# A change to a kernel

A Trainium2 kernel in raw Bass. Each change is traced through the code before it is run; then its result is given, and at the end why.

## The inputs

From the reference program:

~~~python
kernel_name = 'mk_prb_d1_jaxref_r4_4b138d'
~~~

The reference program's inputs, by name, type and shape:

~~~text
L0_attn_x: float32 [2, 4096, 512]
L0_attn_qk_w: float32 [512, 512]
L0_attn_vg_w: float32 [1024, 512]
L0_attn_o_w: float32 [512, 512]
L0_attn_a_w: float32 [16, 512]
L0_attn_b_w: float32 [16, 512]
L0_attn_b_bias: float32 [16]
L0_attn_beta_bias: float32 [16]
L0_attn_A_log: float32 [16]
L0_attn_dt_bias: float32 [16]
L0_attn_q_conv_w: float32 [256, 1, 4]
L0_attn_k_conv_w: float32 [256, 1, 4]
L0_attn_v_conv_w: float32 [512, 1, 4]
L0_ffn_gate_up_packed: int32 [2816, 64]
L0_ffn_gate_up_scales: float16 [4, 2816]
L0_ffn_down_packed: int32 [512, 176]
L0_ffn_down_scales: float16 [11, 512]
~~~

## The kernel

This version passes the check below. Parts that the changes do not touch are left out, as marked.

~~~python
from contextlib import ExitStack
import numpy as np
import concourse.bass as bass
from concourse import mybir
F32 = mybir.dt.float32
F16 = mybir.dt.float16
BF16 = mybir.dt.bfloat16
I32 = mybir.dt.int32
ALU = mybir.AluOpType
ACT = mybir.ActivationFunctionType
AX = mybir.AxisListType
P = 128
NB = 2
C = 512
KB = C // P
H, DK, DV = 16, 16, 32
# ... lines 17 to 22 stand in the diff
NQKV = 8
TAPS = 4
# ... lines 25 to 27 left out
class Counts:
    def __init__(self, nc, ctx, per, credit):
        self.nc, self.ctx, self.per, self.credit = nc, ctx, per, credit
        self.sems, self.now, self.looked_back = {}, {}, set()
        self.apart = (nc.sync, nc.gpsimd)
# ... lines 33 to 36 left out
    def totals(self):
        per = {}
        for (name, where, _), k in self.now.items():
# ... lines 40 to 42 left out
class Pair:
    def __init__(self, cnt, base, off, where):
        self.cnt, self.base, self.off, self.where = cnt, base, off, where
# ... lines 46 to 52 left out
    def done(self, ins, name, n=1):
        ins.then_inc(self.cnt.sem(name), n)
        self.cnt.now[self.key(name)] = self.cnt.now.get(self.key(name), 0) + n
    def need(self, eng, name, k, back=0, apart=False):
        cnt = self.cnt
        if self.where == "prologue":
            eng.wait_ge(cnt.sem(name), k)
            return
        if back:
            cnt.looked_back.add(name)
        per = cnt.per.get(name, 1000)
        rest = (self.off - back) * per + k + (per if name in cnt.credit else 0)
        if cnt.per:
            assert k <= per and (rest >= 1 or isinstance(self.base, int)), (name, k, per, rest)
        if isinstance(self.base, int):
            eng.wait_ge(cnt.sem(name), max(self.base * per + rest, 1))
            return
        eng.wait_ge(cnt.sem(name), self.base * per + max(rest, 1))
        if apart or eng in cnt.apart:
            eng.sem_inc(cnt.sem("carrier"), 1)
    def own(self, eng, name, apart=False):
        self.need(eng, name, self.cnt.now[self.key(name)], apart=apart)
def build(nc, A, out, per, credit):
    NIT = A["x"].shape[1] // P
    scr_a = nc.dram_tensor("scr_a", (NB, NC, CH, H, CH), F32).ap()
    scr_t = nc.dram_tensor("scr_t", (NB, NC, H, CH, CH), F32).ap()
    with ExitStack() as ctx:
        cnt = Counts(nc, ctx, per, credit)
        def sb(name, shape, dt=F32):
            return ctx.enter_context(nc.sbuf_tensor(name, shape, dt))
        wqkv = sb("wqkv", [P, KB, NQKV * P])
# ... lines 84 to 86 left out
        wgu = sb("wgu", [P, KB, 2 * FI])
        wdn = sb("wdn", [P, FM, C])
        cw = sb("cw", [P, NQKV, TAPS])
        ident = sb("ident", [P, P])
        later = sb("later", [P, P])
        upto = sb("upto", [P, P])
# ... lines 93 to 99 stand in the diff
        bias = sb("bias", [P, 2, 2 * H])
        biasS = sb("biasS", [P, 2 * H])
        alog = sb("alog", [P, H])
        negA = sb("negA", [P, H])
        eps = sb("eps", [P, 4])
# ... lines 105 to 107 left out
        inner = sb("inner", [P, FM, NB * P])
        cin = inner[:, :, :].rearrange("p m t -> p (m t)")[:, 0:NQKV * NB * (P + TAPS - 1)].rearrange(
            "p (m b t) -> p m b t", m=NQKV, b=NB)
        halo = sb("halo", [P, NQKV, NB, TAPS - 1])
        qkv = sb("qkv", [P, NQKV, NB * P])
        R = sb("R", [P, NB, H, DV + DK])
        sq = sb("sq", [P, NB, C])
# ... lines 115 to 118 left out
        kt = sb("kt", [P, NB, H * DK])
        knq = sb("knq", [P, NHALF, 2, 2, P])
        kbT = sb("kbT", [P, NHALF, P])
        qtT = sb("qtT", [P, NB, NHALF, P])
# ... lines 123 to 136 stand in the diff
        zz = sb("zz", [P, NB, 2 * H])
        ee = sb("ee", [P, NB, 2 * H])
# ... lines 139 to 141 left out
        ex = sb("ex", [P, NB, 2 * H + NHALF * NC])
# ... lines 143 to 149 left out
        so = sb("so", [P, NB, H])
        ro = sb("ro", [P, NB, H])
        ys = sb("ys", [P, NB])
        yr = sb("yr", [P, NB])
        st = sb("st", [P, NB, 6])
# ... lines 155 to 166 stand in the diff
        for kb in range(KB):
            for q in range(4):
                dq.append((A["gup"][PW * kb:PW * (kb + 1), q * QC:(q + 1) * QC],
                           A["gus"][kb:kb + 1, q * QC:(q + 1) * QC], wgu[:, kb, q * QC:(q + 1) * QC], QC))
        for m in range(FM):
            dq.append((A["dnp"][PW * m:PW * (m + 1), :], A["dns"][m:m + 1, :], wdn[:, m, :], C))
        N_LOAD = 16
        block = ctx.enter_context(nc.Block())
        pro = Pair(cnt, 0, 0, "prologue")
        def run(eng, step):
            step(eng, None, Pair(cnt, 0, 0, "first"), True)
            with eng.Fori(0, NIT - 2) as it:
                t = Pair(cnt, it, 0, "loop")
                step(eng, t, t.next(), True)
            t = Pair(cnt, NIT - 2, 0, "peeled")
# ... lines 182 to 193 stand in the diff
                    n.done(eng.dma_start(xt[:, b, :], A["x"][b, bass.ds((n.number + 1) * P, P), :]), "xl", 16)
            if t:
# ... lines 196 to 201 left out
            n.need(eng, "outd", 16 * NB, back=1)
            for b in range(NB):
                n.done(eng.dma_start(obuf[:, b, :], A["x"][b, bass.ds(n.number * P, P), :]), "xr", 16)
            for b in range(NB):
# ... lines 206 to 208 left out
                for c in range(NC):
                    p0 = (b * NC + c) * H
                    n.done(eng.dma_start(la[p0:p0 + H, :, :], scr_a[b, c].rearrange("j h i -> h j i")), "Al", 16)
            n.need(eng, "T", 1)
# ... lines 213 to 223 stand in the diff
                             (upto[:, :], A["upto"]), (tri[:, :], A["tri"]),
                             (bdmask[:, :], A["bdmask"]), (inch[:, :], A["inch"]),
                             (par[:, :], A["par"]), (shift[:, :], A["shift"]),
                             (cw[:, :, :], A["cw"]),
                             (alog[:, :], A["alog"].broadcast_to([P, H])),
                             (bias[:, 0, :], A["bias1"].broadcast_to([P, 2 * H])),
                             (bias[:, 1, :], A["bias2"].broadcast_to([P, 2 * H])),
# ... lines 231 to 234 left out
                pro.done(eng.dma_start(dst, src), "c0", 16)
            for b in range(NB):
                pro.done(eng.dma_start(xt[:, b, :], A["x"][b, 0:P, :]), "pxl", 16)
            for i, (words, scales, _, w) in enumerate(dq):
                if i >= 2:
                    pro.need(eng, "dq", i - 1)
                for j in range(W):
                    pro.done(eng.dma_start(raw[i % 2][j:P:W, 0:w], words), f"dl{i % 2}", 16)
                pro.done(eng.dma_start(scl[i % 2][:, 0:w], scales.broadcast_to([P, w])), f"dl{i % 2}", 16)
            run(eng, sp_step)
        def pool_step(eng, t, n, more):
            if not n:
                return
            def masked_g(b):
                n.done(eng.tensor_tensor(gm[:, :, :], g[:, b, :].unsqueeze(2).broadcast_to([P, H, CH]),
                                         tri[:, :].unsqueeze(1).broadcast_to([P, H, CH]), ALU.mult), "gm")
            n.need(eng, "g", 1)
            n.need(eng, "S", NB * NC, back=1)
            masked_g(0)
            n.need(eng, "ow", NB, back=1)
            for b in range(NB):
                n.done(eng.tensor_copy(kqn[:, b, 0:H * DK].rearrange("p (h d) -> p h d", d=DK),
                                       g[:, b, :].unsqueeze(2).broadcast_to([P, H, DK])), "gx")
            n.need(eng, "L", 1)
# ... lines 259 to 265 stand in the diff
        @block.gpsimd
        def _(eng):
            for name in sorted(credit):
                eng.sem_inc(cnt.sem(name), per[name])
            pro.need(eng, "c0", 16 * N_LOAD)
            run(eng, pool_step)
        def rsqrt(eng, tile, out_, in_, bias_, name, scale=1.0):
            tile.done(eng.activation(out_, in_, ACT.Ln, bias=bias_, scale=scale), name)
            tile.own(eng, name)
            tile.done(eng.activation(out_, out_, ACT.Exp, scale=-0.5), name)
        def act_step(eng, t, n, more):
            def project(m):
                if not n:
                    return
                n.need(eng, "pj", m + 1)
                if m == 0:
                    n.need(eng, "yd", NB, back=1)
                n.done(eng.activation(cin[:, m, :, TAPS - 1:], PS[:, 4 + m % 2, 0:NB * P].rearrange(
                    "p (b t) -> p b t", b=NB), ACT.Copy), "pcp")
                n.own(eng, "pcp")
                if m == 0:
                    n.need(eng, "halo", 1)
                    n.need(eng, "vT", NB, back=1)
                n.done(eng.activation(qkv[:, m, :].rearrange("p (b t) -> p b t", b=NB), cin[:, m, :, 0:P],
                                      ACT.Copy, scale=cw[:, m, 0:1]), "tap0")
            def ffn(m):
                n.need(eng, "gu", m + 1)
                if m >= 2:
                    n.need(eng, "h", m - 1)
                else:
                    n.need(eng, "h", FM, back=1)
# ... lines 297 to 304 stand in the diff
                                          ACT.Copy), "Ycp")
                    t.done(eng.activation(u[b].rearrange("p (k h s) -> p k h s", k=2, h=HG), XW[:, :, :, 0:DV],
                                          ACT.Copy), "Xcp")
            if n:
                for b in range(NB):
                    n.need(eng, "xT", b + 1)
                    n.need(eng, "gu", FM, back=1)
                    n.done(eng.activation(xnT[:, :, b * P:(b + 1) * P],
                                          PS[:, 4 + b, :].rearrange("p (k t) -> p k t", k=KB), ACT.Copy), "xTcp")
            if t:
                for b in range(NB):
                    t.need(eng, "YT", b + 1)
                    t.need(eng, "ku", NB * NC, back=1)
                    t.done(eng.activation(YT[:, b, :, :].rearrange("p f t -> p (f t)"), PS[:, 6 + b, 0:NHALF * P],
                                          ACT.Copy), "YTcp")
            project(0)
            if n:
                n.need(eng, "zab", 1)
                n.done(eng.activation(ee[:, :, :], zz[:, :, :], ACT.Exp), "e1")
                n.own(eng, "e1")
                n.done(eng.activation(lnz[:, :, :], ee[:, :, 0:H], ACT.Ln, bias=1.0), "ln1")
# ... lines 326 to 342 stand in the diff
                return
            n.need(eng, "cum", NB)
            n.need(eng, "S", NB * NC, back=1)
            n.done(eng.activation(ex[:, :, :].rearrange("p b n -> p (b n)"), PS[:, 2, 0:NB * (2 * H + NHALF * NC)],
                                  ACT.Exp), "gexp")
# ... lines 348 to 354 stand in the diff
            n.need(eng, "go", 1)
            n.need(eng, "o2", NB, back=1)
# ... lines 357 to 359 left out
            n.need(eng, "cv", NQKV)
            n.done(eng.activation(qkv[:, 4:NQKV, :], qkv[:, 4:NQKV, :], ACT.Silu), "sil")
            for b in range(NB):
                n.need(eng, "qkT", b + 1)
                n.need(eng, "oT", b + 1, back=1)
# ... lines 365 to 377 stand in the diff
                    n.need(eng, "gram", b)
                else:
                    n.need(eng, "gram", NB, back=1)
                for e in range(2):
                    n.done(eng.activation(knq[:, :, e, :, :], PS[:, 6, :].rearrange("p (w f t) -> p f w t", w=2,
                                                                                    f=NHALF),
                                          ACT.Copy, scale=par[:, e:e + 1]), "kqcp")
                n.need(eng, "kbT", b + 1)
                n.done(eng.activation(kbT[:, :, :].rearrange("p f t -> p (f t)"), PS[:, 7, 0:NHALF * P], ACT.Copy),
                       "kbcp")
# ... lines 388 to 403 stand in the diff
                n.own(eng, "ysq")
                rsqrt(eng, n, yr[:, b:b + 1], ys[:, b:b + 1], eps[:, 2:3], "yr", scale=1.0 / C)
        @block.scalar
        def _(eng):
            pro.need(eng, "c0", 16 * N_LOAD)
            pro.done(eng.activation(negA[:, :], alog[:, :], ACT.Exp), "pA")
            pro.need(eng, "pmv", 1)
            rsqrt(eng, pro, rst[:, :], mv[:, :, 1], eps[:, 1:2], "prst")
            run(eng, act_step)
        def bc(ap, n):
            return ap.unsqueeze(len(ap.shape)).broadcast_to(list(ap.shape) + [n])
        def ln_stats(eng, tile, name):
            for b in range(NB):
                tile.done(eng.bn_stats(st[:, b, :], xt[:, b, :]), name + "st")
            tile.own(eng, name + "st", apart=True)
# ... lines 419 to 424 left out
        def dequantise(eng):
            for i, (_, _, dst, w) in enumerate(dq):
                pro.need(eng, f"dl{i % 2}", 16 * (W + 1) * (i // 2 + 1))
                def step(ins):
                    pro.done(ins, "dv")
                    pro.own(eng, "dv")
                nb, a, s, q = nib[:, 0:w], t_a[:, 0:w], t_s[:, 0:w], t_g[:, 0:w]
                step(eng.tensor_tensor(nb, raw[i % 2][:, 0:w], shift[:, 0:1].broadcast_to([P, w]),
                                       ALU.logical_shift_right))
                step(eng.tensor_scalar(nb, nb, 15, None, ALU.bitwise_and))
                step(eng.tensor_scalar(s, nb, 8.0, 8.0, ALU.is_ge, ALU.mult))
                step(eng.tensor_tensor(a, nb, s, ALU.subtract))
                step(eng.tensor_scalar(q, a, 4.0, 0.0, ALU.subtract, ALU.max))
                pro.done(eng.tensor_scalar(s, s, -0.125, 0.5, ALU.mult, ALU.add), "dv")
                step(eng.tensor_tensor(q, q, a, ALU.add))
                step(eng.tensor_scalar(a, a, 6.0, 0.0, ALU.subtract, ALU.max))
                step(eng.scalar_tensor_tensor(out=q, in0=a, scalar=2.0, in1=q, op0=ALU.mult, op1=ALU.add))
# ... lines 442 to 449 stand in the diff
                    return
                for k in range(1, TAPS):
                    for mm in (m, m + 1):
                        if k == 1:
                            n.need(eng, "tap0", mm + 1)
                        elif mm == m:
                            n.own(eng, "cva")
                        acc = qkv[:, mm, :].rearrange("p (b t) -> p b t", b=NB)
                        ins = eng.scalar_tensor_tensor(out=acc, in0=cin[:, mm, :, k:k + P], scalar=cw[:, mm, k:k + 1],
                                                       in1=acc, op0=ALU.mult, op1=ALU.add)
                        n.done(ins, "cv" if k == TAPS - 1 else "cva")
            def ffn(m):
                n.need(eng, "sg", m + 1)
                if m == 0:
                    n.own(eng, "halo2")
                n.done(eng.tensor_tensor(inner[:, m, :], sg[:, m % 2, :], PS[:, 4 + m % 2, NB * P:2 * NB * P],
# ... lines 466 to 485 stand in the diff
            if n:
                n.need(eng, "yd", NB, back=1)
                n.done(eng.tensor_copy(cin[:, :, :, 0:TAPS - 1], halo[:, :, :, :]), "halo")
                n.need(eng, "ab", 1)
                n.done(eng.tensor_tensor(z[:, :, :], PS[:, 6, 0:NB * 2 * H].rearrange("p (b n) -> p b n", b=NB),
                                         biasS[:, :].unsqueeze(1).broadcast_to([P, NB, 2 * H]), ALU.add), "z0")
                n.own(eng, "z0")
                n.done(eng.tensor_scalar(zz[:, :, :], z[:, :, :], -1.0, None, ALU.mult), "za")
                n.own(eng, "za")
# ... lines 495 to 498 left out
            if n:
# ... lines 500 to 508 left out
                n.own(eng, "g0")
                n.done(eng.tensor_scalar(g[:, :, :], g[:, :, :], G_FLOOR, None, ALU.max), "g")
                n.own(eng, "b0")
                n.done(eng.tensor_scalar(bet[:, :, :], bet[:, :, :], 2.0, None, ALU.mult), "b0")
            for c in range(1, NC):
# ... lines 514 to 519 left out
            if t:
                for b in range(NB):
                    t.need(eng, "sqo", b + 1)
                    t.done(eng.tensor_reduce(so[:, b, :], sq[:, b, :].rearrange("p (h v) -> p h v", v=DV), AX.X,
# ... lines 524 to 540 stand in the diff
                    t.done(eng.tensor_tensor(obuf[:, b, :], obuf[:, b, :], PS[:, b, :], ALU.add), "of")
            if not n:
                return
            for b in range(NB):
# ... lines 545 to 552 stand in the diff
            n.done(eng.tensor_copy(cn[:, :, H:], rr[:, :, H:]), "cf")
            n.done(eng.tensor_tensor(ckb[:, :, :], rr[:, :, H:], bet[:, :, :], ALU.mult), "cf")
            n.done(eng.tensor_tensor(ckg[:, :, :], rr[:, :, H:], ex[:, :, 0:H], ALU.mult), "cf")
            n.own(eng, "cf")
            n.done(eng.tensor_tensor(cqg[:, :, :], cn[:, :, 0:H], ex[:, :, 0:H], ALU.mult), "cf")
            n.done(eng.tensor_tensor(ckt[:, :, :], ckb[:, :, :], ex[:, :, H:2 * H], ALU.mult), "cf")
            n.own(eng, "cf")
            for b in range(NB):
# ... lines 561 to 567 stand in the diff
                put(kbq[:, b, 0:C // 2].rearrange("p (h d) -> p h d", d=DK), pq[:, H:, :], ckb[:, b, :])
# ... lines 569 to 575 stand in the diff
                n.need(eng, "kbT", b + 1)
                def heads(ap):
                    return ap.rearrange("p (f g e i) -> p g f (e i)", f=NHALF, g=4, e=2)
                Gq = PS[:, 0:4, 0:4 * CH].rearrange("p g (f n) -> p g f n", f=NHALF)
                Gk = PS[:, 0:4, 4 * CH:8 * CH].rearrange("p g (f n) -> p g f n", f=NHALF)
                Db = D[:, b, :, :].rearrange("p h i -> p (h i)")
# ... lines 582 to 589 stand in the diff
                w, r = j + 1, CH - 1 - j
                if j:
                    n.own(eng, "su")
                pr = lp[:, 0:r * w].rearrange("p (c i) -> p c i", c=w)
                n.done(eng.tensor_tensor(pr, la[:, j, j + 1:].unsqueeze(1).broadcast_to([P, w, r]),
                                         bc(lt[:, 0:w, j], r), ALU.mult), "su")
                n.own(eng, "su")
                tail = lt[:, 0:w, j + 1:]
                n.done(eng.tensor_tensor(tail, tail, pr, ALU.subtract), "T" if j == CH - 2 else "su")
                if j % 4 == 3 and nf < FM:
                    ffn(nf)
                    nf += 1
            while nf < FM:
                ffn(nf)
                nf += 1
            if more:
                n.need(eng, "xl", 16 * NB)
                ln_stats(eng, n, "mv")
# ... lines 608 to 615 stand in the diff
        def _(eng):
# ... lines 617 to 623 stand in the diff
            pro.own(eng, "pn")
            pro.done(eng.tensor_scalar(negm[:, :], tri[:, :], 1.0, 30000.0, ALU.subtract, ALU.mult), "pn")
            pro.need(eng, "pA", 1)
            pro.done(eng.tensor_scalar(negA[:, :], negA[:, :], -1.0, None, ALU.mult), "pn")
            pro.need(eng, "pxl", 16 * NB)
            ln_stats(eng, pro, "pmv")
# ... lines 630 to 635 stand in the diff
                    return
                if m < 2:
                    n.need(eng, "xTcp", NB)
                else:
                    n.need(eng, "pcp", m - 1)
                for kb in range(KB):
                    ins = eng.matmul(PS[:, 4 + m % 2, 0:NB * P], wqkv[:, kb, m * P:(m + 1) * P], xnT[:, kb, :],
                                     start=(kb == 0), stop=(kb == KB - 1))
                n.done(ins, "pj")
            def ffn(m):
                if m < 2:
                    n.need(eng, "pcp", NQKV)
                else:
                    n.need(eng, "h", m - 1)
                if n.where == "first" and m == 0:
                    pro.need(eng, "dq", 4 * KB)
                for w in range(2):
                    for kb in range(KB):
                        ins = eng.matmul(PS[:, 4 + m % 2, w * NB * P:(w + 1) * NB * P],
                                         wgu[:, kb, w * FI + m * P:w * FI + (m + 1) * P], xnT[:, kb, :],
# ... lines 656 to 670 stand in the diff
                    if n.where == "first":
                        pro.need(eng, "pxn", b + 1)
                    else:
                        n.need(eng, "xn", b + 1, back=1)
# ... lines 675 to 678 left out
            if t:
                for b in range(NB):
                    t.need(eng, "Ycp", b + 1)
                    for f in range(NHALF):
                        ins = eng.transpose(PS[:, 6 + b, f * P:(f + 1) * P], Y[:, b, f * P:(f + 1) * P], ident[:, :])
                    t.done(ins, "YT")
            if n:
                n.need(eng, "xTcp", NB)
                if t:
                    t.need(eng, "YTcp", 1)
# ... lines 689 to 693 left out
            project(0)
            for c in range(NC):
                s = slice(c * CH, (c + 1) * CH)
# ... lines 697 to 744 stand in the diff
                        ins = eng.matmul(PS[:, b, :], oT[b][:, kb, :], wo[:, kb, :], start=(kb == 0),
# ... lines 746 to 749 left out
            def log_decay(b):
                n.need(eng, "z0", 1)
# ... lines 752 to 754 left out
                n.done(eng.matmul(PS[:, 6 + b, :], identb[:, :], negm[:, :].unsqueeze(1).broadcast_to([P, H, CH]),
# ... lines 756 to 765 left out
            for b in range(NB):
# ... lines 767 to 769 left out
                for f in range(NHALF):
                    o2 = o + 2 * H + f * NC
                    ins = eng.matmul(PS[:, 2, o2:o2 + NC], kqn[:, b, f * P:(f + 1) * P], inch[:, :], start=True,
# ... lines 773 to 776 left out
            for b in range(NB):
                n.need(eng, "sil", 1)
                n.need(eng, "D", b + 1)
# ... lines 780 to 782 left out
            for b in range(NB):
                n.need(eng, "sil", 2)
                n.need(eng, "of", b + 1, back=1)
# ... lines 786 to 793 stand in the diff
                    n.need(eng, "kqcp", 2 * b)
# ... lines 795 to 797 left out
                n.done(ins, "kqT")
# ... lines 799 to 805 stand in the diff
                    n.need(eng, "vcp", NB, apart=True)
                    n.need(eng, "gs", NB, apart=True)
                else:
                    n.need(eng, "AP", b, apart=True)
                for f in range(NHALF):
                    for c in range(NC):
                        s = slice(c * CH, (c + 1) * CH)
                        for e in range(2):
                            for q in range(4):
                                r = slice(q * 32, (q + 1) * 32)
                                o = PS[s, q, 0:8 * CH].rearrange("p (w n i) -> p w n i", w=2, i=CH)[:, :, 2 * f + e, :]
# ... lines 817 to 829 stand in the diff
        @block.tensor
        def _(eng):
            pro.need(eng, "c0", 16 * N_LOAD)
            pro.need(eng, "pz", 6)
            pro.need(eng, "pn", 4)
            run(eng, pe_step)
    return cnt.totals()
def _constants():
    t = np.arange(P)
    same = (t[:, None] // CH) == (t[None, :] // CH)
    f = np.float32
    hd = t // DK
    return {
        "ident": np.eye(P, dtype=f),
# ... lines 844 to 850 stand in the diff
    }
def _layout(inp):
    a = {k: np.asarray(v) for k, v in inp.items()}
    x = a["L0_attn_x"]
    cwt = np.concatenate([a["L0_attn_q_conv_w"], a["L0_attn_k_conv_w"], a["L0_attn_v_conv_w"]])[:, 0, :]
    vg = a["L0_attn_vg_w"]
    z = np.zeros(H, np.float32)
    return {
        "x": x,
        "wqkv": np.concatenate([a["L0_attn_qk_w"], vg[:C]]).T,
        "wg": vg[C:].T,
        "wab": np.concatenate([a["L0_attn_a_w"], a["L0_attn_b_w"]]).T,
        "wo": a["L0_attn_o_w"].T,
        "cw": cwt.reshape(NQKV, P, TAPS).transpose(1, 0, 2),
        "alog": a["L0_attn_A_log"][None, :],
        "bias1": np.concatenate([a["L0_attn_dt_bias"], a["L0_attn_b_bias"]])[None, :],
# ... lines 867 to 887 left out
~~~

## The check

Each version is built for the chip and then run in the instruction-level simulator with its race detector on. The run must end, and the outputs must be finite and agree with the reference within bounds. A version can fail by a data race, a semaphore race, a deadlock, NaN or inf, wrong values, a read of memory that it has not written, or a refusal by the build. The simulator fills memory that was never written with NaN and refuses most reads of bytes that still belong to an earlier tile. The race detector takes semaphore waits and drains, with what follows from them, as order. Queue order serves between TensorE's matmuls and transposes, except in the row-tile case below; on another engine it does not order a compute instruction's write after an earlier compute instruction's read, whatever the distance. It also counts as data races, when nothing orders them, two engines on one PSUM bank and 32-partition quadrant, reads included; two matmuls from different row tiles of one tiling mode into one bank and quadrant; and two Pool instructions in which different Q7 cores both read or both write the same 16 partitions, the cores being counted from each operand's start partition. A wait on an engine's compute instruction covers its earlier compute instructions. Most reads of SBUF or PSUM bytes last written under another tensor's name are refused, padding included.

## Change 1, to the kernel above

~~~diff
--- before.py
+++ after.py
@@ -17,6 +17,8 @@
 HG = 8
 NHALF = H // HG
 CH = 32
+NR = 4
+PV = 2 * DV
 NC = P // CH
 FI = 1408
 FM = FI // P
@@ -93,7 +95,7 @@
         tri = sb("tri", [P, CH])
         negm = sb("negm", [P, CH], BF16)
         identb = sb("identb", [P, P], BF16)
-        bdmask = sb("bdmask", [P, HG * DV])
+        bdmask = sb("bdmask", [P, PV])
         inch = sb("inch", [P, NC])
         par = sb("par", [P, 2])
         shift = sb("shift", [P, 1], I32)
@@ -123,14 +125,15 @@
         work = sb("work", [P, C])
         gm = work[:, :].rearrange("p (h i) -> p h i", h=H)
         lp = work
-        tmp = work[:, :].rearrange("p (f n) -> p f n", f=NHALF)
+        tmp = work[:, 0:NHALF * PV].rearrange("p (f n) -> p f n", f=NHALF)
         D = sb("D", [P, NB, H, CH])
         la = sb("la", [P, CH, CH])
         lt = sb("lt", [P, CH, CH])
-        bd = sb("bd", [P, NB, H, P])
+        stage = sb("stage", [P, 5 * (FI // 2)])
+        tT = stage[:, 0:NB * H * CH].rearrange("p (b h i) -> p b h i", b=NB, h=H)
         Y = sb("Y", [P, NB, H * DK])
         YT = sb("YT", [P, NB, NHALF, P])
-        S = sb("S", [P, NB, NHALF, HG * DV])
+        S = sb("S", [P, NC, NB, NHALF, PV])
         gs = sb("gs", [P, NB, C])
         sg = sb("sg", [P, 2, NB * P])
         z = sb("z", [P, NB, 2 * H])
@@ -155,12 +158,16 @@
         mv = sb("mv", [P, NB, 2])
         rst = sb("rst", [P, NB])
         PS = ctx.enter_context(nc.psum_tensor("PS", [P, 8, 512], F32))
+        def paired(w, b):
+            o = (w * NB + b) * NHALF * PV
+            return PS[:, 0:NR, o:o + NHALF * PV].rearrange("p r (f n) -> p f r n", f=NHALF)
+        def by_pair(ap):
+            return ap.rearrange("p (f r n) -> p f r n", f=NHALF, r=NR)
         QC = FI // 2
-        bdf = bd[:, :, :, :].rearrange("p b h t -> p (b h t)")
-        raw = [bdf[:, i * QC:(i + 1) * QC].bitcast(I32) for i in range(2)]
-        nib = bdf[:, 2 * QC:3 * QC].bitcast(I32)
-        t_s = bdf[:, 3 * QC:4 * QC]
-        t_a = bdf[:, 4 * QC:5 * QC]
+        raw = [stage[:, i * QC:(i + 1) * QC].bitcast(I32) for i in range(2)]
+        nib = stage[:, 2 * QC:3 * QC].bitcast(I32)
+        t_s = stage[:, 3 * QC:4 * QC]
+        t_a = stage[:, 4 * QC:5 * QC]
         scl = [la[:, :, :].rearrange("p j i -> p (j i)").bitcast(F16)[:, i * QC:(i + 1) * QC] for i in range(2)]
         t_g = lt[:, :, :].rearrange("p j i -> p (j i)")[:, 0:QC]
         dq = []
@@ -182,12 +189,6 @@
             step(eng, t, t.next(), False)
             step(eng, Pair(cnt, NIT - 1, 0, "last"), None, False)
         def sp_step(eng, t, n, more):
-            if t:
-                for b in range(NB):
-                    t.need(eng, "X", b + 1)
-                    for c in range(NC):
-                        s = slice(c * CH, (c + 1) * CH)
-                        t.done(eng.dma_start(bd[s, b, :, s], D[s, b, :, :]), "Pbd", 16)
             if more:
                 n.need(eng, "xT", NB)
                 for b in range(NB):
@@ -213,11 +214,11 @@
             n.done(eng.dma_start(scr_t[:, :, :, :, :].rearrange("b c h j i -> (b c h) (j i)"),
                                  lt[:, :, :].rearrange("p j i -> p (j i)")), "Tw", 16)
             n.need(eng, "Tw", 16)
-            n.need(eng, "Pu", NB, back=1)
+            n.need(eng, "X", 1, back=1)
             for b in range(NB):
                 for c in range(NC):
                     s = slice(c * CH, (c + 1) * CH)
-                    n.done(eng.dma_start(bd[s, b, :, s], scr_t[b, c].rearrange("h j i -> j h i")), "Tbd", 16)
+                    n.done(eng.dma_start(tT[s, b, :, :], scr_t[b, c].rearrange("h j i -> j h i")), "Ttok", 16)
         @block.sync
         def _(eng):
             for dst, src in ((ident[:, :], A["ident"]), (later[:, :], A["later"]),
@@ -259,7 +260,7 @@
             masked_g(1)
             n.need(eng, "Tw", 16, back=1)
             if n.where == "first":
-                pro.need(eng, "bd0", 1)
+                pro.need(eng, "dq", len(dq))
             n.done(eng.memset(lt[:, :, :], 0.0), "lt0")
             n.own(eng, "lt0")
             n.done(eng.memset(lt[:, :, :].rearrange("p j i -> p (j i)")[:, 0:CH * CH:CH + 1], 1.0), "lt0")
@@ -297,8 +298,8 @@
                 n.done(eng.activation(sg[:, m % 2, :], PS[:, 4 + m % 2, 0:NB * P], ACT.Silu), "sg")
             if t:
                 t.need(eng, "Aw", 16 * NB)
-                for b in range(NB):
-                    t.need(eng, "X", b + 1)
+                t.need(eng, "X", 1)
+                for b in range(NB):
                     XW = PS[:, 2 * b:2 * b + 2, 0:HG * (DV + DK)].rearrange("p k (h s) -> p k h s", h=HG)
                     t.need(eng, "YT", b + 1, back=1)
                     t.done(eng.activation(Y[:, b, :].rearrange("p (k h s) -> p k h s", k=2, h=HG), XW[:, :, :, DV:],
@@ -326,17 +327,20 @@
             for m in range(1, 5):
                 project(m)
             if t:
-                for b in range(NB):
-                    t.need(eng, "Pu", b + 1)
-                    t.done(eng.activation(sq[:, b, :], PS[:, 2 + b, :], ACT.Square), "sqo")
+                t.need(eng, "Pu", 1)
+                for b in range(NB):
+                    t.done(eng.activation(by_pair(sq[:, b, :]), paired(1, b), ACT.Square), "sqo")
             project(5)
             if t:
-                for b in range(NB):
-                    t.need(eng, "so", b + 1)
-                    rsqrt(eng, t, ro[:, b, :], so[:, b, :], eps[:, 3:4], "ro", scale=1.0 / DV)
-            for b in range(NB):
-                project(6 + b)
-                if t:
+                t.need(eng, "so", NB)
+                rsqrt(eng, t, ro[:, :, :], so[:, :, :], eps[:, 3:4], "ro", scale=1.0 / DV)
+            for m in range(6, NQKV):
+                project(m)
+            if n:
+                ffn(0)
+                ffn(1)
+            if t:
+                for b in range(NB):
                     t.need(eng, "oT", b + 1)
                     t.done(eng.activation(oT[b].rearrange("p k t -> p (k t)"), PS[:, 6 + b, :], ACT.Copy), "oTcp")
             if not n:
@@ -348,7 +352,7 @@
             for b in range(NB):
                 n.need(eng, "L", b + 1)
                 if b == 0:
-                    n.need(eng, "Pbd", 16 * NB * NC, back=1)
+                    n.need(eng, "Pu", 1, back=1)
                 n.done(eng.activation(D[:, b, :, :].rearrange("p h i -> p (h i)"), PS[:, 6 + b, :], ACT.Exp), "D")
             n.need(eng, "cv", 4)
             n.done(eng.activation(qkv[:, 0:4, :], qkv[:, 0:4, :], ACT.Silu), "sil")
@@ -365,13 +369,12 @@
                 n.done(eng.activation(sq[:, b, :], PS[:, 6 + b, :], ACT.Square), "sq")
             for b in range(NB):
                 n.need(eng, "vT", b + 1)
-                n.need(eng, "X", b + 1, back=1)
+                n.need(eng, "X", 1, back=1)
                 n.done(eng.activation(R[:, b, :, 0:DV], PS[:, b, :].rearrange("p (h v) -> p h v", h=H), ACT.Copy),
                        "vcp")
             n.need(eng, "ss", NB)
             rsqrt(eng, n, rr[:, :, :], ss[:, :, :], eps[:, 0:1], "rk")
-            ffn(0)
-            ffn(1)
+            ffn(2)
             for b in range(NB):
                 n.need(eng, "kqT", b + 1)
                 if b:
@@ -388,16 +391,16 @@
                 n.need(eng, "ku", NB * NC, back=1)
                 n.done(eng.activation(qtT[:, b, :, :].rearrange("p f t -> p (f t)"), PS[:, 7, NHALF * P:2 * NHALF * P],
                                       ACT.Copy), "kbcp")
-                ffn(2 + b)
-            for m in range(4, FM):
+                ffn(3 + b)
+            for m in range(5, FM):
                 ffn(m)
             if more:
                 n.need(eng, "mv", 1)
                 rsqrt(eng, n, rst[:, :], mv[:, :, 1], eps[:, 1:2], "rst")
             n.need(eng, "gram", NB)
-            for b in range(NB):
-                n.need(eng, "yd", b + 1)
-                if b:
+            for i, b in enumerate((1, 0)):
+                n.need(eng, "yd", i + 1)
+                if i:
                     n.own(eng, "ysq")
                 n.done(eng.activation(knq[:, :, :, :, :].rearrange("p f e w t -> p (f e w t)")[:, 0:C],
                                       PS[:, 4 + b, :], ACT.Square, accum_out=ys[:, b:b + 1]), "ysq")
@@ -442,8 +445,6 @@
                 step(eng.tensor_tensor(q, q, s, ALU.mult))
                 pro.done(eng.tensor_tensor(dst, q, scl[i % 2][:, 0:w], ALU.mult), "dq")
                 pro.own(eng, "dq")
-            pro.done(eng.memset(bdf[:, :], 0.0), "bd0")
-            pro.own(eng, "bd0")
         def dve_step(eng, t, n, more):
             def conv(m):
                 if not n:
@@ -466,20 +467,23 @@
                                          ALU.mult), "h")
             def u_rows(c):
                 s = slice(c * CH, (c + 1) * CH)
-                for b in range(NB):
-                    t.need(eng, "YS", NB * c + b + 1)
-                    t.need(eng, "Xcp", b + 1)
-                    t.done(eng.tensor_tensor(u[b][s, :], u[b][s, :], PS[s, b, :], ALU.subtract), "u")
+                t.need(eng, "YS", c + 1)
+                t.need(eng, "Xcp", NB)
+                for b in range(NB):
+                    ub = by_pair(u[b][s, :])
+                    t.done(eng.tensor_tensor(ub, ub, paired(0, b)[s], ALU.subtract), "u")
             def state(c):
                 for b in range(NB):
                     t.need(eng, "ku", NB * c + b + 1)
-                    t.done(eng.tensor_tensor(tmp[:, :, :], PS[:, b, :].rearrange("p (f n) -> p f n", f=NHALF),
-                                             bdmask[:, :].unsqueeze(1).broadcast_to([P, NHALF, HG * DV]), ALU.mult),
+                    t.done(eng.tensor_tensor(tmp[:, :, :], PS[:, 6 + b, 0:NHALF * PV].rearrange("p (f n) -> p f n",
+                                                                                              f=NHALF),
+                                             bdmask[:, :].unsqueeze(1).broadcast_to([P, NHALF, PV]), ALU.mult),
                            "tm")
                     t.own(eng, "tm")
                     for f in range(NHALF):
                         k = 2 * H + f * NC + c
-                        ins = eng.scalar_tensor_tensor(out=S[:, b, f, :], in0=S[:, b, f, :], scalar=ex[:, b, k:k + 1],
+                        ins = eng.scalar_tensor_tensor(out=S[:, (c + 1) % NC, b, f, :], in0=S[:, c, b, f, :],
+                                                       scalar=ex[:, b, k:k + 1],
                                                        in1=tmp[:, f, :], op0=ALU.mult, op1=ALU.add)
                         t.done(ins, "S" if f == NHALF - 1 else "S0")
                     t.own(eng, "S")
@@ -524,17 +528,25 @@
                                              ALU.add), "so")
             conv(4)
             if t:
-                for b in range(NB):
-                    t.need(eng, "ro", 2 * (b + 1))
-                    oh = sq[:, b, :].rearrange("p (h v) -> p h v", v=DV)
-                    t.done(eng.tensor_tensor(oh, PS[:, 2 + b, :].rearrange("p (h v) -> p h v", v=DV),
-                                             bc(ro[:, b, :], DV), ALU.mult), "o1")
+                t.need(eng, "ro", 2)
+                for b in range(NB):
+                    for f in range(NHALF):
+                        hs = slice(f * HG, (f + 1) * HG)
+                        oh = sq[:, b, hs.start * DV:hs.stop * DV].rearrange("p (r e v) -> p r e v", r=NR, e=2)
+                        rb = bc(ro[:, b, hs].rearrange("p (r e) -> p r e", e=2), DV)
+                        ins = eng.tensor_tensor(oh, PS[:, 0:NR, (NB + b) * NHALF * PV + f * PV:][:, :, 0:PV].rearrange(
+                            "p r (e v) -> p r e v", e=2), rb, ALU.mult)
+                        t.done(ins, "o1" if f == NHALF - 1 else "o1a")
                     t.own(eng, "o1")
                     t.need(eng, "gs", NB)
                     t.done(eng.tensor_tensor(sq[:, b, :], sq[:, b, :], gs[:, b, :], ALU.mult), "o2")
             conv(6)
+            if n and n.where == "first":
+                dequantise(eng)
             if n:
                 n.done(eng.tensor_copy(halo[:, :, :, :], cin[:, :, :, P:]), "halo2")
+                ffn(0)
+                ffn(1)
             if t:
                 for b in range(NB):
                     t.need(eng, "ow", b + 1)
@@ -545,8 +557,6 @@
                 n.need(eng, "sq", b + 1)
                 n.done(eng.tensor_reduce(ss[:, b, :], sq[:, b, :].rearrange("p (h d) -> p h d", d=DK), AX.X,
                                          ALU.add), "ss")
-            if n.where == "first":
-                dequantise(eng)
             n.need(eng, "rk", 2)
             n.need(eng, "gexp", 1)
             n.done(eng.tensor_scalar(cn[:, :, 0:H], rr[:, :, 0:H], float(DK) ** -0.5, None, ALU.mult), "cf")
@@ -561,7 +571,7 @@
                 pq = PS[:, 6 + b, :].rearrange("p (h d) -> p h d", d=DK)
                 if b == 0:
                     n.need(eng, "Aw", 16 * NB, back=1)
-                    n.need(eng, "Pu", NB, back=1)
+                    n.need(eng, "Pu", 1, back=1)
                 def put(dst, src, coef, name="pr"):
                     n.done(eng.tensor_tensor(dst, src, bc(coef, DK), ALU.mult), name)
                 put(kqn[:, b, :].rearrange("p (h d) -> p h d", d=DK), pq, cn[:, b, :])
@@ -569,7 +579,7 @@
                 put(kbq[:, b, C // 2:].rearrange("p (h d) -> p h d", d=DK), pq[:, 0:H, :], cqg[:, b, :])
                 put(kt[:, b, :].rearrange("p (h d) -> p h d", d=DK), pq[:, H:, :], ckt[:, b, :])
                 put(R[:, b, :, DV:], pq[:, H:, :], ckg[:, b, :], "prod")
-                ffn(b)
+            ffn(2)
             for b in range(NB):
                 n.need(eng, "gram", b + 1)
                 n.need(eng, "D", b + 1)
@@ -582,8 +592,10 @@
                 n.done(eng.tensor_tensor(heads(kbq[:, b, :]), Gk, heads(Db), ALU.mult), "A")
                 n.own(eng, "A")
                 n.done(eng.tensor_tensor(heads(Db), Gq, heads(Db), ALU.mult), "AP")
-                ffn(2 + b)
-            nf = 4
+                ffn(3 + b)
+            ffn(5)
+            ffn(6)
+            nf = 7
             n.need(eng, "lt0", 2)
             n.need(eng, "Al", 16 * NB * NC)
             for j in range(CH - 1):
@@ -608,8 +620,8 @@
                 n.need(eng, "rst", 2)
                 ln_apply(eng, n, "xn")
             n.need(eng, "xr", 16 * NB)
-            for b in range(NB):
-                n.need(eng, "yr", 2 * (b + 1))
+            for i, b in enumerate((1, 0)):
+                n.need(eng, "yr", 2 * (i + 1))
                 n.done(eng.scalar_tensor_tensor(out=obuf[:, b, :], in0=PS[:, 4 + b, :], scalar=yr[:, b:b + 1],
                                                 in1=obuf[:, b, :], op0=ALU.mult, op1=ALU.add), "yo")
         @block.vector
@@ -617,7 +629,7 @@
             for i, v in enumerate((1e-6, 1e-5, 1e-6, float(np.finfo(np.float32).eps))):
                 pro.done(eng.memset(eps[:, i:i + 1], v), "pz")
             pro.done(eng.memset(halo[:, :, :, :], 0.0), "pz")
-            pro.done(eng.memset(S[:, :, :, :], 0.0), "pz")
+            pro.done(eng.memset(S[:, :, :, :, :], 0.0), "pz")
             pro.need(eng, "c0", 16 * N_LOAD)
             pro.done(eng.tensor_copy(identb[:, :], ident[:, :]), "pn")
             pro.done(eng.tensor_tensor(biasS[:, :], bias[:, 0, :], bias[:, 1, :], ALU.add), "pn")
@@ -630,6 +642,14 @@
             pro.need(eng, "prst", 2)
             ln_apply(eng, pro, "pxn")
             run(eng, dve_step)
+        def times_state(eng, w, rows, b, c):
+            s = slice(c * CH, (c + 1) * CH)
+            for f in range(NHALF):
+                for r in range(NR):
+                    q = slice(r * 32, (r + 1) * 32)
+                    ins = eng.matmul(paired(w, b)[s, f, r, :], rows[q, b, f, s], S[q, c, b, f, :],
+                                     start=(w + b + f == 0), stop=(w == 0), skip_group_check=True)
+            return ins
         def pe_step(eng, t, n, more):
             def project(m):
                 if not n:
@@ -656,15 +676,16 @@
                                          start=(kb == 0), stop=(kb == KB - 1))
                 n.done(ins, "gu")
             if t:
-                for b in range(NB):
-                    t.need(eng, "Tbd", 16 * NB * NC)
-                    if b == 0:
-                        t.need(eng, "AP", NB)
+                t.need(eng, "Ttok", 16 * NB * NC, apart=True)
+                t.need(eng, "AP", NB, apart=True)
+                w = DV + DK
+                for b in range(NB):
                     for h in range(H):
-                        w = DV + DK
-                        ins = eng.matmul(PS[:, 2 * b + h // HG, (h % HG) * w:(h % HG + 1) * w], bd[:, b, h, :],
-                                         R[:, b, h, :], start=True, stop=True)
-                    t.done(ins, "X")
+                        for c in range(NC):
+                            s = slice(c * CH, (c + 1) * CH)
+                            ins = eng.matmul(PS[s, 2 * b + h // HG, (h % HG) * w:(h % HG + 1) * w], tT[s, b, h, :],
+                                             R[s, b, h, :], start=True, stop=True, skip_group_check=True)
+                t.done(ins, "X")
             if n:
                 n.need(eng, "yo", NB, back=1)
                 for b in range(NB):
@@ -697,48 +718,58 @@
                 if t:
                     for b in range(NB):
                         if c:
-                            t.need(eng, "S", NB * (c - 1) + b + 1)
+                            t.need(eng, "S", NB * (c - 1) + b + 1, apart=True)
                         else:
-                            t.need(eng, "YTcp", b + 1)
-                            t.need(eng, "Xcp", NB)
-                        for f in range(NHALF):
-                            ins = eng.matmul(PS[s, b, f * HG * DV:(f + 1) * HG * DV], YT[:, b, f, s], S[:, b, f, :],
-                                             start=True, stop=True, skip_group_check=True)
-                        t.done(ins, "YS")
-                    for b in range(NB):
-                        for f in range(NHALF):
-                            eng.matmul(PS[s, 2 + b, f * HG * DV:(f + 1) * HG * DV], qtT[:, b, f, s], S[:, b, f, :],
-                                       start=(f == 0), stop=False, skip_group_check=True)
+                            t.need(eng, "YTcp", b + 1, apart=True)
+                            t.need(eng, "Xcp", NB, apart=True)
+                        ins = times_state(eng, 0, YT, b, c)
+                    t.done(ins, "YS")
+                    if c:
+                        for b in range(NB):
+                            times_state(eng, 1, qtT, b, c - 1)
                 project(c + 1)
                 if t:
                     for b in range(NB):
-                        t.need(eng, "u", NB * c + b + 1)
+                        t.need(eng, "u", NB * c + b + 1, apart=True)
+                        if n and c + b == 0:
+                            n.need(eng, "z0", 1, apart=True)
                         for f in range(NHALF):
-                            ins = eng.matmul(PS[:, b, f * HG * DV:(f + 1) * HG * DV], kt[s, b, f * P:(f + 1) * P],
-                                             u[b][s, f * HG * DV:(f + 1) * HG * DV], start=True, stop=True,
+                            for r in range(NR):
+                                ins = eng.matmul(PS[r * 32:(r + 1) * 32, 6 + b, f * PV:(f + 1) * PV],
+                                                 kt[s, b, f * P + r * 32:f * P + (r + 1) * 32],
+                                                 u[b][s, (f * NR + r) * PV:(f * NR + r + 1) * PV], start=True,
+                                                 stop=True, skip_group_check=True)
+                        t.done(ins, "ku")
+            if t:
+                for b in range(NB):
+                    ins = times_state(eng, 1, qtT, b, NC - 1)
+                t.done(ins, "qS")
+                t.own(eng, "qS", apart=True)
+                for b in range(NB):
+                    for h in range(H):
+                        f, r, e = h // HG, h % HG // 2, h % 2
+                        for c in range(NC):
+                            s = slice(c * CH, (c + 1) * CH)
+                            ins = eng.matmul(paired(1, b)[s, f, r, e * DV:(e + 1) * DV], D[s, b, h, :],
+                                             u[b][s, h * DV:(h + 1) * DV], start=False, stop=True,
                                              skip_group_check=True)
-                        t.done(ins, "ku")
-            if t:
-                for b in range(NB):
-                    t.need(eng, "Pbd", 16 * NB * NC)
-                    for h in range(H):
-                        ins = eng.matmul(PS[:, 2 + b, h * DV:(h + 1) * DV], bd[:, b, h, :],
-                                         u[b][:, h * DV:(h + 1) * DV], start=False, stop=(h == H - 1),
-                                         skip_group_check=True)
-                    t.done(ins, "Pu")
+                t.done(ins, "Pu")
             project(5)
-            for b in range(NB):
-                project(6 + b)
-                if t:
+            for m in range(6, NQKV):
+                project(m)
+            if n:
+                ffn(0)
+                ffn(1)
+            if t:
+                t.need(eng, "S", NB * NC)
+                for b in range(NB):
                     t.need(eng, "o2", b + 1)
-                    if n and b == 0:
-                        n.need(eng, "z0", 1)
                     for m in range(KB):
                         ins = eng.transpose(PS[:, 6 + b, m * P:(m + 1) * P], sq[:, b, m * P:(m + 1) * P],
                                             ident[:, :])
                     t.done(ins, "oT")
             if t:
-                t.need(eng, "S", NB * NC)
+                t.need(eng, "o2", NB)
                 for b in range(NB):
                     t.need(eng, "oTcp", b + 1)
                     for kb in range(KB):
@@ -786,8 +817,7 @@
                 for m in range(4):
                     ins = eng.transpose(PS[:, b, m * P:(m + 1) * P], qkv[:, 4 + m, b * P:(b + 1) * P], ident[:, :])
                 n.done(ins, "vT")
-            ffn(0)
-            ffn(1)
+            ffn(2)
             for b in range(NB):
                 n.need(eng, "prod", NB)
                 if b:
@@ -799,7 +829,7 @@
                 for m in range(4):
                     ins = eng.transpose(PS[:, 7, m * P:(m + 1) * P], kbq[:, b, m * P:(m + 1) * P], ident[:, :])
                 n.done(ins, "kbT")
-                ffn(2 + b)
+                ffn(3 + b)
                 n.need(eng, "kqcp", 2 * (b + 1), apart=True)
                 n.need(eng, "kbcp", 2 * (b + 1), apart=True)
                 if b == 0:
@@ -817,13 +847,14 @@
                                 ins = eng.matmul(o, kbT[r, f, s], knq[r, f, e, :, s], start=True, stop=True,
                                                  skip_group_check=True)
                 n.done(ins, "gram")
-            for m in range(4, FM):
+            for m in range(5, FM):
                 ffn(m)
-            n.need(eng, "h", FM)
             if n.where == "first":
                 pro.need(eng, "dq", len(dq))
-            for b in range(NB):
+            for b in (1, 0):
                 for m in range(FM):
+                    if b == 1 and m in (0, FM - 1):
+                        n.need(eng, "h", FM - 1 if m == 0 else FM)
                     ins = eng.matmul(PS[:, 4 + b, :], inner[:, m, b * P:(b + 1) * P], wdn[:, m, :],
                                      start=(m == 0), stop=(m == FM - 1))
                 n.done(ins, "yd")
@@ -844,7 +875,7 @@
         "later": (same & (t[:, None] > t[None, :])).astype(f),
         "upto": (same & (t[:, None] <= t[None, :])).astype(f),
         "tri": ((t[:, None] % CH) <= np.arange(CH)[None, :]).astype(f),
-        "bdmask": (hd[:, None] == np.arange(HG * DV)[None, :] // DV).astype(f),
+        "bdmask": ((hd[:, None] % 2) == np.arange(PV)[None, :] // DV).astype(f),
         "inch": ((t[:, None] // CH) == np.arange(NC)[None, :]).astype(f),
         "par": ((hd[:, None] % 2) == np.arange(2)[None, :]).astype(f),
         "shift": ((t[:, None] % W) * 4).astype(np.int32),
~~~

### Trace

1. Hunks in order.
- Constants NR=4, PV=64. bdmask shrinks to 64 columns. tmp becomes 128 columns of work. bd goes; stage and its view tT arrive. S gains a chunk dimension.
- paired views of banks 0-3 and the by_pair rearrange arrive; raw, nib, t_s, t_a move into stage.
- SP loses the Pbd copies; T now goes to tT under Ttok, after X back=1.
- Pool waits on dq instead of bd0.
- ACT: X, Pu and ro counts change, ffn(0) and ffn(1) move ahead of oTcp, D waits on Pu, ysq runs for b=1 then 0.
- DVE: u_rows, state, o1 and yo order change; dequantise and ffn(0..1) move up.
- PE: times_state, X, ku, qS, Pu in 32-row tiles; oT waits S; yd order is reversed.
- Constant bdmask changes.

2. Space: bd was 2·16·128·4 = 16384 bytes per partition and stage is 3520·4 = 14080. S is 4·2·2·64·4 = 4096, as 2·2·256·4 was. The total shrinks.

3. paired geometry: o = (w·2+b)·128, so w=0 fills columns 0-255 and w=1 fills 256-511 of banks 0-3. The last block ends at 384+128 = 512, inside the bank.

4. Row tiles in times_state: `rows[q, b, f, s]` with q = 32r goes to bank r, quadrant c. Each bank and quadrant gets one row tile, r. X before it uses row tile c into quadrant c; the waits on YTcp and Xcp carry `apart=True` at c=0, and the S waits follow for c=1..3. Pu uses row tile c into banks r where qS used row tile r; `t.own(eng, "qS", apart=True)` stands between. No two row tiles meet unordered.

5. Does accumulation hold? `start=(w + b + f == 0)` clears bank r, quadrant c once per chunk. The Trainium skill's PSUM page states that such a start clears the whole bank in the written quadrants, and that a later matmul without it overwrites where the bit is clear. So Y·S for the other b and f, and q·S at columns 256 up, overwrite; Pu with start=False then adds to q·S. No second start hits that bank and quadrant before sqo and o1 read it.

6. Engine overlap in banks 0-3: after YS for chunk c, PE writes q·S into quadrant c-1 while DVE reads `paired(0, b)[s]` in quadrant c. Quadrants differ. DVE's read of c-1 ended before S of c-1, on which PE waited. For c=3, qS writes quadrant 3 after ku, which waited for u=8. Clean.

7. Banks 6 and 7: ku for (c,b) writes four quadrants of bank 6+b from row tile c. Before c=0,b=0, ab sits in bank 6, and z0 is awaited with apart. YT is released by YTcp. ku(c+1) follows u(c+1), which DVE issues after state(c) and its own wait on S. oT in banks 6 and 7 waits `"S", NB * NC`, so DVE's last read has ended.

8. S slots: state(c) reads slot c, writes (c+1)%4. State(3) writes slot 0 while qS reads slot 3. Slot 0's readers on PE, times_state(0,·,0) and (1,·,0), precede ku(3), which DVE awaits. Slot 3 is rewritten by state(2) of the next trip after a later ku. The memset covers every slot, and pz still counts 4+1+1 = 6. With bdmask, partition (r,e,d) keeps columns 32e..32e+31, matching `(f * NR + r) * PV` in u.

9. qtT: its last read (qS, c=3) now follows the last ku, yet ACT rewrites it after `"ku", NB * NC, back=1`. Is that a race? ACT has already waited for Pu of the same t, before sqo and again at D, and Pu comes after qS on PE with a wait. Closed by the Pu wait.

10. D without the Pbd copy: PE reads D directly. AP=2 is awaited before X. ACT rewrites D after `"Pu", 1, back=1`. tT is overwritten by DMA only after X back=1; in the first trip, T comes after dequantise on DVE, so stage is free. DMA writes rows j on partitions s with [h,i], and X takes tT[s,b,h,:] as lhsT, the same block bd held on its diagonal.

11. Operand shapes: u_rows and o1 use three free dimensions, as `heads` already does in a tensor_tensor with AP. o1 maps (r,e,v) to head f·8+2r+e, matching Pu's f, r, e. One PSUM input each; u's SBUF and PSUM slices start in the same quadrant.

12. First-trip deadlock? DVE reaches dequantise after conv(6), needing tap0 up to 8; ACT provides those from pcp alone. PE ffn(0) needs pcp=8 and dq≥16; SP's loads need only dq. Pool's lt memset needs all dq, since t_g lies in lt. No cycle appears.

13. ffn order: PE issues 0,1,2,3,4,5..10; ffn(2) needs h=1, ffn(4) needs h=3, which DVE issues before its wait on gram. PE's gram for b=1 needs AP=1, before DVE's ffn(3). ACT's ffn(4) follows its b=1 copies. inner overlaps cin, but `n.own(eng, "halo2")` precedes the write of h(0), and tap0=8 covers ACT's reads. Counts run to 11.

14. yd: b=1 goes first into bank 5 after h≥10; h(10) is in bank 4 (10%2=0), and m=10 waits h=11. Bank 5's last reader is m=9, covered. ACT and DVE follow the same (1,0) order with counts 1, 2 and 2, 4.

15. ow into banks 0 and 1 waits `"o2", NB`, so o1's reads of all four banks have ended. The sqo reads ended before so, ro and o1. The lines placing go, and the output DMA, are left out; whether go shares banks 4 and 5 with the moved ffn(0..1), and which name that DMA awaits, are not shown.

16. Forecast: no printed line leaves a fault. The riskiest access is Pu accumulating from other row tiles onto q·S, closed by `t.own(eng, "qS", apart=True)`. A pass is expected, with the unseen go lines as the main doubt, which would show as a bank race.

Verdict before the run: it passes the check (chance of passing: 74 in 100).

### Result

The version passed the check.

## Why change 1 passed

A near version failed with a data race:

~~~text
PsumBankConflict: PSUM bank conflict (core 0): DVE READ(PS) and the earlier PE WRITE(PS) both use PSUM bank 0, partitions 0-31, and nothing orders them: the earlier instruction is PE instruction #515 and engine DVE is only synchronized with PE instructions through #498.
Prior Instruction I-3720 :  PE Matmult out=[dt.float32@PS_set+384:[[4096, 32], [1, 64]]] in=[dt.float32@S_set+128:[[256, 32], [1, 64]], dt.float32@qtT_set+256:[[512, 32], [1, 32]]] start_tensor_calc=False stop_tensor_calc=False tile_size=(32, 32) tile_position=(0, 0) 
[cut]
~~~

From that version to this one (the hunks that bear on the fault; 5 others are left out):

~~~diff
--- before.py
+++ after.py
@@ -134,5 +134,5 @@
         Y = sb("Y", [P, NB, H * DK])
         YT = sb("YT", [P, NB, NHALF, P])
-        S = sb("S", [P, NB, NHALF, PV])
+        S = sb("S", [P, NC, NB, NHALF, PV])
         gs = sb("gs", [P, NB, C])
         sg = sb("sg", [P, 2, NB * P])
@@ -468,7 +468,7 @@
             def u_rows(c):
                 s = slice(c * CH, (c + 1) * CH)
-                for b in range(NB):
-                    t.need(eng, "YS", NB * c + b + 1)
-                    t.need(eng, "Xcp", b + 1)
+                t.need(eng, "YS", c + 1)
+                t.need(eng, "Xcp", NB)
+                for b in range(NB):
                     ub = by_pair(u[b][s, :])
                     t.done(eng.tensor_tensor(ub, ub, paired(0, b)[s], ALU.subtract), "u")
@@ -483,5 +483,6 @@
                     for f in range(NHALF):
                         k = 2 * H + f * NC + c
-                        ins = eng.scalar_tensor_tensor(out=S[:, b, f, :], in0=S[:, b, f, :], scalar=ex[:, b, k:k + 1],
+                        ins = eng.scalar_tensor_tensor(out=S[:, (c + 1) % NC, b, f, :], in0=S[:, c, b, f, :],
+                                                       scalar=ex[:, b, k:k + 1],
                                                        in1=tmp[:, f, :], op0=ALU.mult, op1=ALU.add)
                         t.done(ins, "S" if f == NHALF - 1 else "S0")
@@ -642,4 +643,12 @@
             ln_apply(eng, pro, "pxn")
             run(eng, dve_step)
+        def times_state(eng, w, rows, b, c):
+            s = slice(c * CH, (c + 1) * CH)
+            for f in range(NHALF):
+                for r in range(NR):
+                    q = slice(r * 32, (r + 1) * 32)
+                    ins = eng.matmul(paired(w, b)[s, f, r, :], rows[q, b, f, s], S[q, c, b, f, :],
+                                     start=(w + b + f == 0), stop=(w == 0), skip_group_check=True)
+            return ins
         def pe_step(eng, t, n, more):
             def project(m):
@@ -715,12 +723,9 @@
                             t.need(eng, "YTcp", b + 1, apart=True)
                             t.need(eng, "Xcp", NB, apart=True)
-                        for w, rows in enumerate((YT, qtT)):
-                            for f in range(NHALF):
-                                for r in range(NR):
-                                    q = slice(r * 32, (r + 1) * 32)
-                                    ins = eng.matmul(paired(w, b)[s, f, r, :], rows[q, b, f, s], S[q, b, f, :],
-                                                     start=(w + b + f == 0), stop=(w == 0), skip_group_check=True)
-                            if w == 0:
-                                t.done(ins, "YS")
+                        ins = times_state(eng, 0, YT, b, c)
+                    t.done(ins, "YS")
+                    if c:
+                        for b in range(NB):
+                            times_state(eng, 1, qtT, b, c - 1)
                 project(c + 1)
                 if t:
@@ -738,14 +743,16 @@
             if t:
                 for b in range(NB):
-                    for k in range(NR):
-                        for f in range(NHALF):
-                            for e in range(2):
-                                for r in range(NR):
-                                    h, c = f * HG + 2 * r + e, (r - k) % NC
-                                    s = slice(c * CH, (c + 1) * CH)
-                                    ins = eng.matmul(paired(1, b)[s, f, r, e * DV:(e + 1) * DV], D[s, b, h, :],
-                                                     u[b][s, h * DV:(h + 1) * DV], start=False,
-                                                     stop=True, skip_group_check=True)
-                    t.done(ins, "Pu")
+                    ins = times_state(eng, 1, qtT, b, NC - 1)
+                t.done(ins, "qS")
+                t.own(eng, "qS", apart=True)
+                for b in range(NB):
+                    for h in range(H):
+                        f, r, e = h // HG, h % HG // 2, h % 2
+                        for c in range(NC):
+                            s = slice(c * CH, (c + 1) * CH)
+                            ins = eng.matmul(paired(1, b)[s, f, r, e * DV:(e + 1) * DV], D[s, b, h, :],
+                                             u[b][s, h * DV:(h + 1) * DV], start=False, stop=True,
+                                             skip_group_check=True)
+                t.done(ins, "Pu")
             project(5)
             for m in range(6, NQKV):
~~~

The easiest place to break was banks 0 to 3, where PE writes Y·S and q·S and DVE reads Y·S. The checker's printed rule decides: two engines on one PSUM bank and 32-partition quadrant, unordered, is a data race, even at different columns. The PSUM skill page agrees.

The near version looped `for w, rows in enumerate((YT, qtT))` and signalled `YS` between the halves. The message's PE write fits b=1, c=0, f=0, r=0 of the `qtT` half: `PS_set+384` is (1·2+1)·128, `S_set+128` is b=1, and `qtT_set+256` is b=1. PE #515 less #498 is 17, which is eight q·S for b=0, eight Y·S for b=1 and this one. So DVE had likely waited only for b=0's `YS`, and its read is likely the first subtraction in `u_rows`.

Here `times_state(eng, 1, qtT, b, c - 1)` runs one chunk late, in quadrant c-1, while DVE reads quadrant c. The wait on `S` for c-1 puts DVE's earlier read of that quadrant before it. One `YS` after both batches, with `t.need(eng, "YS", c + 1)`, keeps b=1's Y·S out of b=0's read. The chunk dimension of `S` keeps the old state for the late product.

On a chip. No chip run of this version is shown, and a pass in the simulator leaves that open.

The trace in hindsight. The forecast was right. Step 6 decided it: it separates the quadrants and finds the `S` wait, which covers the pair in the message. It did not examine b=1's Y·S beside DVE's read for b=0, which the single `YS` closes. Step 16 named another access, `Pu` over q·S, as riskiest.

Step 12 is false in "ACT provides those from pcp alone": `tap0` for m=0 also waits on `halo` and on `vT` with back=1. DVE issues `halo` before its conv calls, and the run ended, so neither wait closed a cycle.

Step 7's order of `u_rows` and `state` rested partly on left-out lines. Step 15's doubt about `go` and the output DMA is settled for the simulator by the pass.

To carry over. When PE work is packed into several columns of one PSUM bank, check each write issued after the signal against the reader's bank and 32-partition quadrant, not its columns. If a product is postponed to avoid that, check that its inputs are kept until then.
